# A change to a kernel

A Trainium2 kernel in Tile. Each change is traced through the code before it is run; then its result is given, and at the end why.

## The inputs

The reference program's inputs, by name, type and shape:

~~~text
x: float32 [1, 512, 512]
ctx_1024: float32 [1, 8192, 512]
itok_BxS_0_4095: int32 [1, 512]
itok_BxS2_1_4095: int32 [1, 8192]
L0_xattn_W_q: float32 [512, 512]
L0_xattn_b_q: float32 [512]
L0_xattn_W_kv: float32 [512, 1024]
L0_xattn_b_kv: float32 [1024]
L0_xattn_W_o: float32 [512, 512]
L0_xattn_b_o: float32 [512]
L0_attn_w_qkv: float32 [512, 1536]
L0_attn_w_o: float32 [512, 512]
L0_attn_log_scale: float32 [16]
L0_ffn_router_w: float32 [32, 512]
L0_ffn_router_bias: float32 [32]
L0_ffn_gate_w: float32 [32, 128, 512]
L0_ffn_up_w: float32 [32, 128, 512]
L0_ffn_down_w: float32 [32, 512, 128]
L0_ffn_sgate_w: float32 [512, 512]
L0_ffn_sup_w: float32 [512, 512]
L0_ffn_sdown_w: float32 [512, 512]
~~~

## The kernel

This version passes the check below. Parts that the changes do not touch are left out, as marked.

~~~python
import numpy as np
import concourse.bass as bass
import concourse.bacc as _bacc
import concourse.tile as tile
from concourse import mybir
from concourse.bass_utils import run_bass_kernel_spmd
F32 = mybir.dt.float32
F32R = mybir.dt.float32r
F16 = mybir.dt.float16
I32 = mybir.dt.int32
U32 = mybir.dt.uint32
AF = mybir.ActivationFunctionType
# ... lines 13 to 19 stand in the diff
T2 = 8192
H = 16
BT = 256
NB = T2 // BT
E = 32
SCALE = float(1.0 / np.sqrt(32.0))
MROW = 64.0
TWO_PI_1 = 6.28125
TWO_PI_2 = float(np.floor((2 * np.pi - TWO_PI_1) * 2.0**20) / 2.0**20)
TWO_PI_3 = float(np.float32(2 * np.pi - TWO_PI_1 - TWO_PI_2))
INV_2PI = float(np.float32(1 / (2 * np.pi)))
MAGIC = 12582912.0
PI_LO = 3.1415925
HALF_PI = float(np.float32(np.pi / 2))
LN2_HI = 0.693359375
LN2_LO = float(np.float32(np.log(2.0) - 0.693359375))
ZEROS_IM = (14.134725142, 21.022039639, 25.01085758, 30.424876126, 32.935061588, 37.586178159,
            40.918719012, 43.327073281, 48.005150881, 49.773832478, 52.970321478, 56.446247697,
            59.347044003, 60.831778525, 65.112544048, 67.079810529)
C_ID = 0
# ... lines 40 to 52 stand in the diff
R_ONE = 128
R_SLOT = 256
R_END = 384
def _consts():
    c = np.zeros((128, C_END), np.float32)
    p = np.arange(128)
    c[:, C_ID:C_ID + 128] = np.eye(128)
    m = np.arange(32)
    for j in range(4):
        c[:, C_EJ + 32 * j:C_EJ + 32 * j + 32] = (m % 4 == j)[None, :]
        c[:, C_SEL + 128 * j:C_SEL + 128 * j + 128] = p[:, None] == (32 * (p // 32) + j)[None, :]
    rope = np.float32(1) / (10000.0 ** (np.arange(0, 32, 2) / 32)).astype(np.float32)
    gamma = np.asarray(ZEROS_IM, np.float32)
# ... lines 66 to 71 stand in the diff
    p = np.arange(128)
# ... lines 73 to 79 stand in the diff
    p = np.arange(128)
    r = np.zeros((128, R_END), np.float16)
    r[:, R_LT:R_LT + 128] = p[:, None] < p[None, :]
    r[:, R_ONE:R_ONE + 128] = 1
    r[:, R_SLOT:R_SLOT + 128] = p[None, :] + 1
# ... lines 85 to 90 stand in the diff
    return r
def _mask():
    p = np.arange(128)
    return np.concatenate([np.where(p[:, None] > p[None, :], -30000.0, 0.0), np.eye(128)], 1).astype(np.float16)
# ... lines 95 to 97 left out
KORDER = (0, 1, 2, 3, 0, 1)
QORDER = (0, 1, 0, 1, 2, 3)
class _Bufs:
    def __init__(self, pool, bufs):
        self.pool, self.bufs = pool, bufs
    def tile(self, shape, dtype, **kw):
        kw.setdefault("bufs", self.bufs)
        return self.pool.tile(shape, dtype, **kw)
class Kernel:
    def __init__(self, tc, nc, t, nb=NB, dbg=None):
        self.tc, self.nc, self.t, self.nb, self.dbg = tc, nc, t, nb, dbg or {}
        self.least = 1.0e-30
        self.rings, self.ring_pools = [], []
    def pool(self, name, bufs=1, side="left", space=None):
        kw = {} if space is None else {"space": space}
        return self.tc.tile_pool(name=name, bufs=bufs, side=side, reuse_waits="tile", **kw)
    def split(self, hi, lo, src, lo_eng=None, hi_eng=None):
        nc = self.nc
        if hi_eng is None:
            nc.scalar.copy(hi, src)
        else:
            hi_eng.tensor_copy(hi, src)
        (lo_eng or nc.vector).tensor_tensor(lo, src, hi if hi.dtype == F16 else hi.bitcast(F32), ALU.subtract)
    def mm3(self, out, terms, start=True, stop=True):
        n = len(terms)
        for i, (lh, ll, rh, rl) in enumerate(terms):
# ... lines 124 to 142 stand in the diff
        mv = pool.tile([128, n, 2], F32, tag="ln_mv", name="ln_mv", bufs=2)
        for i, x in enumerate(xs):
            st = pool.tile([128, 6], F32, tag="ln_st", name="ln_st", bufs=2)
            nc.vector.bn_stats(st[:], x)
            nc.vector.bn_aggr(mv[:, i, :], st[:])
        v = pool.tile([128, 3, n], F32, tag="ln_v", name="ln_v", bufs=2)
        v, y, w = v[:, 0, :], v[:, 1, :], v[:, 2, :]
        nc.vector.tensor_scalar(v, mv[:, :, 1], 1e-5, None, ALU.add)
        nc.vector.tensor_scalar(y.bitcast(I32), v.bitcast(I32), 1, None, ALU.logical_shift_right)
        nc.vector.tensor_scalar(y.bitcast(I32), y.bitcast(I32), -1.0, float(0x5F3759DF), ALU.mult, ALU.add)
        for _ in range(3):
            nc.vector.tensor_tensor(w, y, y, ALU.mult)
            nc.vector.scalar_tensor_tensor(w, w, -0.5, v, ALU.mult, ALU.mult)
            nc.vector.scalar_tensor_tensor(y, w, 1.5, y, ALU.add, ALU.mult)
        return [(mv[:, i, 0:1], y[:, i:i + 1]) for i in range(n)]
    def lnT_chunk(self, c, xh, xl, x, pool, psum, tag, stats=None):
        nc = self.nc
        xn = pool.tile([128, 512], F32, tag="xn", name="xn", bufs=2)
        mean, rstd = stats or self.ln_stats([x], pool)[0]
        nc.vector.tensor_scalar(xn[:], x, mean, rstd, ALU.subtract, ALU.mult)
        ps = psum.tile([128, 4, 128], F32, tag=tag, name="lnT")
        for kc in range(4):
            nc.tensor.transpose(ps[:, kc, :], xn[:, kc * 128:(kc + 1) * 128], self.ident)
        q = slice(c * 128, c * 128 + 128)
        self.split(xh[:, :, q], xl[:, :, q], ps[:])
    def prep(self, raw):
        hi = self.cpool.tile([128, 4, BT], F32R, tag="chi", name="chi")
        lo = self.cpool.tile([128, 4, BT], F32R, tag="clo", name="clo")
        for i in (0, 2):
            self.nc.scalar.copy(hi[:, i:i + 2, :], raw[:, i:i + 2, :])
        self.nc.vector.tensor_tensor(lo[:], raw[:], hi[:].bitcast(F32), ALU.subtract)
        return hi, lo
    def kpiece(self, c, kab, x, pool, w, bias, n=BT):
        hi, lo = c
        ps = pool.tile([128, 512], F32, tag="proj", name="kps")
        self.mm3(ps[:, :n], [(w[0][:, kc, x * 128:x * 128 + 128], w[1][:, kc, x * 128:x * 128 + 128],
                              hi[:, kc, :], lo[:, kc, :]) for kc in range(4)])
        self.nc.scalar.activation(kab[:, x // 2, x % 2, :], ps[:, :n], AF.Identity, bias=bias[:, x:x + 1])
    def krot(self, kab, cs, out, n=BT):
        for _ in self.krot_steps(kab, cs, out, n):
            pass
    def krot_steps(self, kab, cs, out, n=BT):
        nc = self.nc
        cos = cs[:, 0:1, :].unsqueeze(1).to_broadcast([128, 2, 2, n])
# ... lines 187 to 205 stand in the diff
            self.nc.sync.dma_start(dst[16 * r:16 * r + 16, heads, :], v[x])
    def load_raw(self, b):
# ... lines 208 to 217 stand in the diff
        if half == 0:
            st[cc] = st["pool"].tile([128, 512], F32, tag="proj", name="vps")
        ps, t = st[cc], slice(cc * 128, cc * 128 + 128)
        self.mm3(ps[:], [(hi[:, kc, t], lo[:, kc, t], self.wv[0][:, kc, :], self.wv[1][:, kc, :])
                         for kc in ((0, 1), (2, 3))[half]], start=half == 0, stop=half == 1)
        if half == 1:
            v = self.vpool.tile([128, 512], F32, tag="v", name="v", bufs=8)
            self.nc.scalar.copy(v[:], ps[:])
            st.setdefault("v", []).append(v)
    def build(self):
        tc, nc, t = self.tc, self.nc, self.t
# ... lines 229 to 244 stand in the diff
            self.attn(False)
            self.moe()
            flag = top.tile([1, 1], I32, name="flag")
            with self.pool("fin") as fin, self.pool("finp", space=PSUM) as finp:
# ... lines 249 to 260 left out
    def load_split(self, pool, staging, name, tag, lo_eng=None, n=512, pieces=1, hi_eng=None):
        nc = self.nc
        tags = tag if isinstance(tag, tuple) else (tag + "h", tag + "l")
        hi = pool.tile([128, 4, n], F32R, tag=tags[0], name=name + "_hi")
        lo = pool.tile([128, 4, n], F32R, tag=tags[1], name=name + "_lo")
        step = 4 // pieces
        for i in range(pieces):
            s = slice(i * step, (i + 1) * step)
            raw = staging[0].tile([128, step, n], F32, tag=staging[1], name=name + "_raw", bufs=staging[2])
            nc.sync.dma_start(raw[:], self.t[name][:, s, :])
            self.split(hi[:, s, :], lo[:, s, :], raw[:], lo_eng, hi_eng)
        return hi, lo
    def xattn(self):
        tc, nc, t = self.tc, self.nc, self.t
        nb = self.nb
        left = self.pool("att")
        att = left.__enter__()
        right = [self.pool("proj", side="right")]
        self.wp = self.cpool = self.kpool = wp = right[0].__enter__()
        self.vpool = att
# ... lines 281 to 359 stand in the diff
            pvc = self.pool("pv", space=PSUM)
            pvp = pvc.__enter__()
            spc = self.pool("sp", 3, space=PSUM)
            spp = spc.__enter__()
            acc = lp.tile([128, 16, 512], F32, name="acc")
            pvs = [pvp.tile([128, 512], F32, name=f"pv{j}") for j in range(4)]
            nch = nb * 2
# ... lines 367 to 375 left out
            def sum_mm(j, src, last):
                for c in range(4):
# ... lines 378 to 388 stand in the diff
                    kab = self.kpool.tile([128, 2, 2, BT], F32, tag="kab", name="kab", bufs=2)
                    st = {"pool": projp}
                    cur, curcs = nxt, css[tgt]
                elif right[0] is not None:
                    right[0].__exit__(None, None, None)
                    right[0] = None
                    psl = projp.tile([128, 512], F32, tag="proj", name="psl")
                    self.open_qkv()
# ... lines 397 to 403 stand in the diff
                    cc, j = divmod(u, 4)
                    P = lp.tile([128, 4, 512], F32, tag="P", name="P", bufs=3)
                    def s_mm(jj):
                        h = 4 * j + jj
                        ps = spp.tile([128, 512], F32, tag="s", name="s")
                        nc.tensor.matmul(ps[:], kst[0:98, h, cc * 128:cc * 128 + 128], qst[0:98, h, :],
# ... lines 410 to 429 left out
                        if j == 3:
                            sum_mm(j, lambda c: acc[:, 4 * j + c, :], False)
# ... lines 432 to 437 stand in the diff
                            if u == 3:
                                sc = self.dpool.tile([256, 4, BT], F16, tag="ks", name="ks", bufs=3)
                                steps = self.krot_steps(kab, curcs, sc[:].rearrange("(g p) x t -> p g x t", p=128))
                                pend = (sc, ksts[tgt % 3])
# ... lines 442 to 445 left out
                        if u == 2 and tgt + 1 < nb:
                            nxt = self.prep(raw)
# ... lines 448 to 451 left out
            ms = tc.manual_schedule()
# ... lines 453 to 496 left out
    def load_qkv(self, lo_eng=None, hi_eng=None):
        nc = self.nc
        self.wqkv = tuple(self.aw.tile([128, 4, 1536], F32R, name="wqkv" + s) for s in "hl")
        for kc in range(4):
            for s in range(3):
                raw = self.ow.tile([128, 1, 512], F32, tag="st", name="wqkv_raw", bufs=2)
# ... lines 503 to 532 stand in the diff
        ps, xn = {}, {}
        def residual(c):
            ps[c] = psum.tile([128, 512], F32, tag=tags[c // 2], name="o")
            nc.tensor.matmul(ps[c][:], self.ident, res[:, c, :], start=True, stop=False)
        def project(c):
            q = slice(c * 128, c * 128 + 128)
            self.mm3(ps[c][:], [(oh[:, j, q], ol[:, j, q], w[0][:, j, :], w[1][:, j, :]) for j in range(4)],
                     start=False)
            nc.scalar.copy(res[:, c, :], ps[c][:])
        def rows_of(c, stats):
            xn[c] = pool.tile([128, 512], F32, tag=rows[0], name="xn", bufs=rows[1])
# ... lines 544 to 568 left out
    def attn(self, gen):
# ... lines 570 to 574 left out
        at = atc.__enter__()
        x = xp.tile([128, 4, 512], F32, name="xres")
        bo = xp.tile([128, 512], F32, name="bo")
        self.cst3 = xp.tile([128, C_END3], F32, name="cst3")
# ... lines 579 to 581 left out
        order = tc.manual_schedule()
# ... lines 583 to 586 left out
        qst = at.tile([128, 16, 512], F16, name="qst2")
        kst = at.tile([128, 16, 512], F16, name="kst2")
        vs = at.tile([128, 4, 512], F32, name="v2")
        mk = at.tile([128, 256], F16, name="mk")
        mask, id16 = mk[:, 0:128], mk[:, 128:256]
# ... lines 592 to 605 stand in the diff
                nc.vector.tensor_scalar(k0[:, ab, :], heads, tk[:, ab, 0:1], None, ALU.mult)
            ps = psum.tile([128, 512], F32, tag=tag, name="ref2", bufs=4 if tag == "o" else 1)
            for ab in range(2):
                nc.tensor.matmul(ps[0:8, :], k0[:, ab, :], tq[:, ab, :], start=ab == 0, stop=ab == 1)
            rw = at.tile([8, 512], F16, tag="rw", name="rw2")
            nc.scalar.activation(rw[:], ps[0:8, :], AF.Copy, scale=-1.0 / MROW)
            nc.sync.dma_start(qst[96:97, 8 * g:8 * g + 8, :], rw[:])
        with self.pool("atps", 2, space=PSUM) as psp:
            qk = {}
            def project(g, w, half):
                if half == 0:
                    qk[g, w] = psp.tile([128, 2, 512], F32, tag="qk", name="qk")
                tk = slice(half * 256, half * 256 + 256)
                for ab in range(2):
                    o = w * 512 + (g * 2 + ab) * 128
                    self.mm3(qk[g, w][:, ab, tk], [(wh[:, kc, o:o + 128], wl[:, kc, o:o + 128],
                                                    xh[:, kc, tk], xl[:, kc, tk]) for kc in range(4)])
            tr = {}
            def turn(c, xn):
                tr[c] = psp.tile([128, 4, 128], F32, tag="o", name="lnT", bufs=4)
                for kc in range(4):
                    nc.tensor.transpose(tr[c][:, kc, :], xn[:, kc * 128:(kc + 1) * 128], self.ident)
                q = slice(c * 128, c * 128 + 128)
                nc.scalar.copy(xh[:, :, q], tr[c][:])
            def low(c):
# ... lines 631 to 636 stand in the diff
            if not gen:
                self.check(0)
            if "x1" in self.dbg and not gen:
                nc.sync.dma_start(self.dbg["x1"], x[:])
            self.owc.__exit__(None, None, None)
            def rotate(g, w):
                ps = qk[g, w]
                cos = cs[:, g:g + 1, :].to_broadcast([128, 2, 512])
                sin = cs[:, 2 + g:3 + g, :].to_broadcast([128, 2, 512])
                t1 = (at if g else aq).tile([128, 2, 512], F32, tag=f"t1{g}", name="t1", bufs=2)
                t2 = aq.tile([128, 2, 512], F32, tag="t2", name="t2")
                nc.vector.tensor_tensor(t1[:], ps[:], cos, ALU.mult)
                nc.vector.tensor_tensor(t2[:], ps[:], sin, ALU.mult)
                nc.vector.tensor_tensor(t1[:, 0, :], t1[:, 0, :], t2[:, 1, :], ALU.subtract)
                nc.vector.tensor_tensor(t1[:, 1, :], t1[:, 1, :], t2[:, 0, :], ALU.add)
                return t1
            def spread(g, w, t1):
                late = g == 1 and w == 1
                hl = (at if late else aq).tile([128, 2, 2, 512], F16, tag="hl2", name="hl2", bufs=1 if late else 2)
# ... lines 656 to 671 left out
            tk = rotate(0, 1)
# ... lines 673 to 683 left out
            tk = rotate(1, 1)
# ... lines 685 to 695 left out
                        ps = gmp.tile([128, 512], F32, tag="proj", name="m2ps")
# ... lines 697 to 735 left out
                pv[j] = pvp.tile([128, 512], F32, tag="pv", name="pv2")
# ... lines 737 to 758 left out
    def open_o(self, name, bufs=2):
# ... lines 760 to 762 left out
        self.wo = tuple(ow.tile([128, 4, 512], F32R, name=name + "_" + n) for n in "hl")
        raws = []
        for s in range(4):
            raws.append(ow.tile([128, 512], F32, tag="st", name=name + "_raw", bufs=bufs))
# ... lines 767 to 777 left out
    def put_rows(self, m, qst, pool, psum):
        nc = self.nc
        mt = psum.tile([128, 512], F32, tag="proj", name="mt")
# ... lines 781 to 785 left out
        md = self.dpool.tile([16, 2, 512], F16, tag="md", name="md")
        nc.sync.dma_start(md[:], mh[:])
        nc.sync.dma_start(qst[96:98, :, :], md[:].rearrange("h r q -> r h q"))
    def xattn_general(self):
        tc, nc, t = self.tc, self.nc, self.t
        with (self.pool("gatt") as gp, self.pool("genp", 2, space=PSUM) as pp):
            self.kpool = self.vpool = gp
# ... lines 793 to 799 stand in the diff
            nc.vector.memset(m[:], -3.0e38)
            wkc = self.pool("gwk")
            wk = wkc.__enter__()
            self.wk = self.load_split(wk, (wk, "st", 1), "wk", "wk", pieces=4)
            self.wv = self.load_split(wk, (wk, "st", 1), "wv", "wv", pieces=4)
            def keys(b):
# ... lines 806 to 813 stand in the diff
                    self.kpiece(c, kab, x, pp, self.wk, self.bk)
                sc = self.dpool.tile([256, 4, BT], F16, tag="gks", name="gks")
                self.krot(kab, cs, sc[:].rearrange("(g p) x t -> p g x t", p=128))
                self.stack(sc[:], kst, KORDER)
                return c
            with tc.For_i(0, self.nb, 1) as b:
# ... lines 820 to 822 left out
                        ps = pp.tile([128, 512], F32, tag="proj", name="gms")
# ... lines 824 to 832 left out
            with tc.For_i(0, self.nb, 1) as b:
# ... lines 834 to 839 left out
                for j in range(4):
                    pv = pp.tile([128, 512], F32, tag="gpv", name="gpv")
                    for cc in range(2):
                        P = gp.tile([128, 4, 512], F32, tag="P", name="gP")
                        for jj in range(4):
                            ps = pp.tile([128, 512], F32, tag="proj", name="gs")
# ... lines 846 to 852 left out
                        for jj in range(4):
                            nc.tensor.matmul(psl[32 * jj:32 * jj + 32, :],
                                             self.cst[:, C_EJ + 32 * j:C_EJ + 32 * j + 32], P[:, jj, :],
                                             start=cc == 0 and j == 0, stop=cc == 1 and j == 3)
                    nc.vector.tensor_tensor(pvo[:, j, :], pvo[:, j, :], pv[:], ALU.add)
                nc.vector.tensor_tensor(pls[:], pls[:], psl[:], ALU.add)
            wkc.__exit__(None, None, None)
            self.open_qkv()
# ... lines 861 to 884 stand in the diff
            self.wq_next = 0
        pool = self.pool(f"ring{len(self.rings)}", side=side)
        self.rings.append(pool.__enter__())
        self.ring_pools.append(pool)
    def load_ring(self):
        for _ in range(RING[len(self.rings) - 1]):
# ... lines 891 to 909 left out
    def moe(self):
# ... lines 911 to 915 left out
        order = tc.manual_schedule()
        order.__enter__()
        self.open_ring("left")
        with self.pool("mo") as mo, self.pool("mop", 2, space=PSUM) as mp:
            rw = mo.tile([128, 4, 32], F32, name="rw")
# ... lines 921 to 933 left out
            def shared_gu(k):
                gu = []
                for i in range(2):
                    gu.append(mp.tile([128, 512], F32, tag="a", name="sgu"))
# ... lines 938 to 1041 left out
            def floats():
                pad = mo.tile([128, 2, 48], F32, name="pad")
                nc.gpsimd.memset(pad[:], 0.0)
                X = mo.tile([128, 4, 32], F32, name="X")
# ... lines 1046 to 1065 left out
                slot = mo.tile([128, 4, 32], F32, name="slot")
# ... lines 1067 to 1228 left out
                ps = fp.tile([128, 4, 128], F32, tag="t2", name="lnT")
# ... lines 1230 to 1240 left out
            rw = ff.tile([128, 4, 32], F32, name="rw")
# ... lines 1242 to 1274 left out
                tmp = ff.tile([128, 32], F32, tag="tmp", name="tmp", bufs=2)
# ... lines 1276 to 1329 left out
def layout(x, ctx_1024, itok_BxS_0_4095, itok_BxS2_1_4095, L0_xattn_W_q, L0_xattn_b_q, L0_xattn_W_kv,
# ... lines 1331 to 1337 left out
    sg, su, sd = (a(v).reshape(-1, 512) for v in (L0_ffn_sgate_w, L0_ffn_sup_w, L0_ffn_sdown_w))
    def ex(w):
        return w.reshape(w.shape[0], 128, 4, 128).transpose(0, 3, 2, 1).reshape(w.shape[0], 128, 512)
    we = np.stack([ex(g), ex(u), d.transpose(0, 2, 1)], 2)
    ws = np.stack([ex(sg.reshape(4, 128, 512)), ex(su.reshape(4, 128, 512)), sd.T.reshape(4, 128, 512)], 2)
    return {
        "cst": _consts(), "cst2": _consts2(), "cst3": _consts3(), "rows": _rows(), "mask": _mask(), "route": _route(),
# ... lines 1345 to 1351 stand in the diff
        "wo": _kc(a(L0_xattn_W_o)), "bo": a(L0_xattn_b_o).reshape(1, 512),
        "wqkv": _kc(np.concatenate([_perm_pair(wqkv[:, :512]), _perm_pair(wqkv[:, 512:1024]), wqkv[:, 1024:]], 1)),
        "wao": _kc(a(L0_attn_w_o)),
        "ls": np.ascontiguousarray(np.repeat(a(L0_attn_log_scale).reshape(2, 8), 16, axis=1).T),
        "rw": _kc(np.ascontiguousarray(a(L0_ffn_router_w).T)), "rb": a(L0_ffn_router_bias).reshape(1, 32),
        "we": np.ascontiguousarray(we), "ws": np.ascontiguousarray(ws),
# ... lines 1358 to 1369 left out
~~~

## The check

Each version is built for the chip and then run in the instruction-level simulator with its race detector on. The run must end, and the outputs must be finite and agree with the reference within bounds. A version can fail by a data race, a semaphore race, a deadlock, NaN or inf, wrong values, a read of memory that it has not written, or a refusal by the build. The simulator fills memory that was never written with NaN and refuses most reads of bytes that still belong to an earlier tile. Tile gives a tile its slot at its first write; tiles of one tag take their slots in the order in which the code first writes them, while other ready work may be reordered; a deadlock over slots is found when the kernel is built.

## Change 1, to the kernel above

~~~diff
--- before.py
+++ after.py
@@ -13,7 +13,7 @@
 ALU = mybir.AluOpType
 AX = mybir.AxisListType
 PSUM = bass.MemoryType.PSUM
-ENGINES = {mybir.EngineType.PE}
+ENG = mybir.EngineType
 DRAM = bass.MemoryType.DRAM
 D = 512
 S = 512
@@ -40,13 +40,13 @@
 C_EJ = 128
 C_SEL = C_EJ + 128
 C_FREQ = C_SEL + 512
-C_END = C_FREQ + 4
+C_HEAD = C_FREQ + 4
+C_END = C_HEAD + 8
 C_IOTA = 0
 C_ALT = C_IOTA + 32
 C_PART = C_ALT + 32
 C_TOK = C_PART + 4
-C_HEAD = C_TOK + 4
-C_END3 = C_HEAD + 8
+C_END3 = C_TOK + 4
 NFLOAT = 8
 NSLOT = E + NFLOAT
 R_LT = 0
@@ -66,6 +66,7 @@
     c[:, C_FREQ] = rope[p % 16]
     c[:, C_FREQ + 1] = (np.float32(1.0) / (gamma / gamma[0]))[p % 16]
     c[:, C_FREQ + 2] = HALF_PI
+    c[:, C_HEAD:C_HEAD + 8] = p[:, None] // 16 == np.arange(8)[None, :]
     return c
 def _consts3():
     c = np.zeros((128, C_END3), np.float32)
@@ -73,7 +74,6 @@
     c[:, C_IOTA:C_IOTA + 32] = np.arange(32)[None, :]
     c[:, C_ALT:C_ALT + 32] = (E - 1) * 128 - 128 * np.arange(32)[None, :]
     c[:, C_PART] = p
-    c[:, C_HEAD:C_HEAD + 8] = p[:, None] // 16 == np.arange(8)[None, :]
     c[:, C_TOK:C_TOK + 4] = p[:, None] + 128 * np.arange(4)[None, :]
     return c
 def _route():
@@ -85,6 +85,9 @@
     return r
 def _consts2():
     return np.ascontiguousarray(np.broadcast_to(np.arange(512, dtype=np.float32), (128, 512)))
+def _sel():
+    p = np.arange(128)
+    return (p[:, None] == p[None, :] % 16).astype(np.float32)
 def _rows():
     r = np.zeros((4, 8192), np.float16)
     r[2:4] = MROW
@@ -124,19 +127,29 @@
             self.nc.tensor.matmul(out, lh, rh, start=start and i == 0, stop=False)
             self.nc.tensor.matmul(out, lh, rl, start=False, stop=False)
             self.nc.tensor.matmul(out, ll, rh, start=False, stop=stop and i == n - 1)
-    def sincos(self, cos, sin, ang, pool, tag, n, eng):
+    def fma(self, eng, out, a, c, b, tmp):
+        if eng is self.nc.vector:
+            eng.scalar_tensor_tensor(out, a, c, b, ALU.mult, ALU.add)
+        else:
+            eng.tensor_scalar(tmp, a, c, None, ALU.mult)
+            eng.tensor_tensor(out, tmp, b, ALU.add)
+    def reduce_angle(self, ang, k, eng, tmp=None):
+        for _ in self.reduce_steps(ang, k, eng, tmp):
+            pass
+    def reduce_steps(self, ang, k, eng, tmp):
+        eng.tensor_scalar(k, ang, INV_2PI, MAGIC, ALU.mult, ALU.add)
+        eng.tensor_scalar(k, k, MAGIC, None, ALU.subtract)
+        for c in (TWO_PI_1, TWO_PI_2, TWO_PI_3):
+            self.fma(eng, ang, k, -c, ang, tmp)
+            yield
+    def sincos(self, cos, sin, ang, k):
         nc = self.nc
-        k = pool.tile([128, n], F32, tag=tag, name="sc_k")
         hp = self.cst[:, C_FREQ + 2:C_FREQ + 3]
-        eng.tensor_scalar(k[:], ang, INV_2PI, MAGIC, ALU.mult, ALU.add)
-        eng.tensor_scalar(k[:], k[:], MAGIC, None, ALU.subtract)
-        for c in (TWO_PI_1, TWO_PI_2, TWO_PI_3):
-            eng.scalar_tensor_tensor(ang, k[:], -c, ang, ALU.mult, ALU.add)
-        nc.scalar.activation(k[:], ang, AF.Abs)
-        nc.scalar.activation(cos, k[:], AF.Sin, bias=hp, scale=-0.5)
+        nc.scalar.activation(k, ang, AF.Abs)
+        nc.scalar.activation(sin, k, AF.Sin, bias=hp, scale=-0.5)
         nc.scalar.activation(ang, ang, AF.Sin, scale=0.5)
-        eng.scalar_tensor_tensor(sin, ang, 2.0, cos, ALU.mult, ALU.mult)
-        nc.scalar.activation(cos, k[:], AF.Sin, bias=hp, scale=-1.0)
+        nc.scalar.activation(cos, k, AF.Sin, bias=hp, scale=-1.0)
+        nc.vector.scalar_tensor_tensor(sin, ang, 2.0, sin, ALU.mult, ALU.mult)
     def ln_stats(self, xs, pool):
         nc = self.nc
         n = len(xs)
@@ -187,19 +200,20 @@
         sin = cs[:, 1:2, :].unsqueeze(1).to_broadcast([128, 2, 2, n])
         t1 = self.kpool.tile([128, 2, 2, n], F32, tag="t1", name="t1")
         t2 = self.kpool.tile([128, 2, 2, n], F32, tag="t2", name="t2")
+        self.rot = t1
         nc.vector.tensor_tensor(t1[:], kab[:], cos, ALU.mult)
         yield
         nc.vector.tensor_tensor(t2[:], kab[:], sin, ALU.mult)
         yield
         nc.vector.tensor_tensor(t1[:, :, 0, :], t1[:, :, 0, :], t2[:, :, 1, :], ALU.subtract)
+        hl = self.kpool.tile([128, 2, 2, 2, n], F16, tag="hl", name="hl", bufs=2)
+        nc.scalar.copy(hl[:, :, 0, 0, :], t1[:, :, 0, :])
         nc.vector.tensor_tensor(t1[:, :, 1, :], t1[:, :, 1, :], t2[:, :, 0, :], ALU.add)
+        nc.scalar.copy(hl[:, :, 0, 1, :], t1[:, :, 1, :])
         yield
-        hl = self.kpool.tile([128, 2, 2, 2, n], F16, tag="hl", name="hl", bufs=2)
-        for g in range(2):
-            nc.scalar.copy(hl[:, g, 0], t1[:, g])
         nc.vector.tensor_tensor(hl[:, :, 1], t1[:], hl[:, :, 0], ALU.subtract)
-        for g in range(2):
-            nc.sync.dma_start(out[:, g], hl[:, g].rearrange("p a b n -> p (a b) n"))
+        self.hl = hl
+        nc.sync.dma_start(out, hl[:].rearrange("p g a b n -> p g (a b) n"))
     def stack(self, src, dst, order, heads=slice(0, 16)):
         v = src.rearrange("(h i) x t -> x i h t", i=16)
         for r, x in enumerate(order):
@@ -208,10 +222,9 @@
         raw = self.cpool.tile([128, 4, BT], F32, tag="raw", name="raw")
         self.nc.sync.dma_start(raw[:], self.t["ctx"][b * 128:b * 128 + 128])
         return raw
-    def load_cs(self, b, eng=None):
+    def load_cs(self, b):
         cs = self.cpool.tile([128, 2, BT], F32, tag="cs", name="cs", bufs=3)
-        for g in range(8):
-            (eng or self.nc.gpsimd).dma_start(cs[16 * g:16 * g + 16, :, :], self.cs16[:, :, b * BT:(b + 1) * BT])
+        self.nc.gpsimd.dma_start(cs[:], self.csd[b].unsqueeze(0).to_broadcast([8, 16, 2, BT]))
         return cs
     def vpiece(self, c, cc, half, st):
         hi, lo = c
@@ -229,16 +242,15 @@
         with (self.pool("top") as top, tc.tile_pool(name="dram", bufs=1, space=DRAM) as dpool):
             self.dpool = dpool
             cst = top.tile([128, C_END], F32, name="cst")
-            nc.scalar.dma_start(cst[:], t["cst"])
             self.cst = cst
             self.ident = cst[:, C_ID:C_ID + 128]
             self.bias = top.tile([128, 12], F32, name="bias")
             nc.scalar.dma_start(self.bias[:], t["xb"])
             self.bk, self.bq, self.bv = self.bias[:, 0:4], self.bias[:, 4:8], self.bias[:, 8:12]
             self.good = top.tile([128, 3], F32, name="good")
-            self.qd = dpool.tile([256, 4, 512], F16, name="qd")
-            self.cs16 = dpool.tile([16, 2, T2], F32, name="cs16")
-            self.acs = dpool.tile([128, 4, 512], F32, name="acs")
+            self.qd = [dpool.tile([256, 4, 256], F16, name=f"qd{i}") for i in range(2)]
+            self.csd = dpool.tile([NB, 16, 2, BT], F32, name="csd")
+            self.acs = dpool.tile([128, 2, 512], F32, name="acs")
             self.xattn()
             if "stop" in self.dbg:
                 return
@@ -281,79 +293,175 @@
         qst = att.tile([128, 16, 512], F16, name="qst")
         ksts = [att.tile([128, 16, BT], F16, name=f"kst{i}") for i in range(3)]
         self.cpool = _Bufs(wp, 2)
-        with self.pool("pro") as pro, self.pool("prop", 4, space=PSUM) as prop:
-            pos = pro.tile([128, 1280], I32, tag="s4", name="pos")
-            nc.gpsimd.dma_start(pos[:, 0:768], t["ypos"][0:1, 0:768].to_broadcast([128, 768]))
-            nc.gpsimd.dma_start(pos[:, 768:1280], t["xpos"].to_broadcast([128, 512]))
-            x = []
-            def load_x(c):
-                x.append(pro.tile([128, 512], F32, tag="s0", name="x", bufs=4))
-                nc.sync.dma_start(x[c][:], t["x"][:, c, :])
-            load_x(0)
-            load_x(1)
-            raws = {}
-            load_x(2)
-            load_x(3)
-            self.wk = self.load_split(wp, (pro, "s5", 2), "wk", "wk", pieces=2)
-            raws[0] = self.load_raw(0)
-            chunks = {0: self.prep(raws[0])}
-            stats = self.ln_stats([xc[:] for xc in x], pro)
-            xh = pro.tile([128, 4, 512], F32R, tag="s6", name="xh")
-            xl = pro.tile([128, 4, 512], F32R, tag="s7", name="xl")
-            for c in range(4):
-                self.lnT_chunk(c, xh, xl, x[c][:], pro, prop, "proj", stats[c])
-            ang = pro.tile([128, 1280], F32, tag="s3", name="ang")
-            nc.vector.tensor_scalar(ang[:], pos[:], self.cst[:, C_FREQ:C_FREQ + 1], None, ALU.mult)
-            csa = pro.tile([128, 2, 1280], F32, tag="s2", name="csa")
-            self.sincos(csa[:, 0, :], csa[:, 1, :], ang[:], pro, "s4", 1280, nc.vector)
-            csq = csa[:, :, 768:1280]
-            css = {b: csa[:, :, b * BT:b * BT + BT] for b in range(3)}
-            blocks = {}
-            def project(b):
-                kab = self.kpool.tile([128, 2, 2, BT], F32, tag="kab", name="kab", bufs=2)
+        ms = tc.manual_schedule(engines={ENG.PE, ENG.SP, ENG.Activation})
+        ms.__enter__()
+        order = tc.manual_schedule(engines={ENG.DVE, ENG.Pool})
+        order.__enter__()
+        with self.pool("pro") as pro, self.pool("prop", 6, space=PSUM) as prop:
+            def load_w(name):
+                tiles = []
+                for kc in range(4):
+                    raw = att.tile([128, 512], F32, tag="v", name=name, bufs=8)
+                    nc.sync.dma_start(raw[:], t[name][:, kc, :])
+                    tiles.append(raw)
+                return tiles
+            raws = {0: self.load_raw(0)}
+            wkr = load_w("wk")
+            posq = pro.tile([128, 768], I32, tag="s6", name="posq")
+            nc.gpsimd.dma_start(posq[:, 0:512], t["xpos"].to_broadcast([128, 512]))
+            nc.gpsimd.dma_start(posq[:, 512:768], t["ypos"][0:1, 0:256].to_broadcast([128, 256]))
+            nc.sync.dma_start(self.cst[:], t["cst"])
+            x = load_w("x")
+            raws[1] = self.load_raw(1)
+            wqr = load_w("wq")
+            pos = [pro.tile([128, 512], I32, tag="s4", name="pos", bufs=2) for _ in range(2)]
+            for i in range(2):
+                nc.sync.dma_start(pos[i][:], t["ypos"][:, i * 512:i * 512 + 512])
+            nc.sync.dma_start(qst[97:98, :, :], t["rows"][0:1, :].rearrange("o (h q) -> o h q", q=512))
+            for kk in ksts:
+                nc.sync.dma_start(kk[96:98, :, :], t["rows"][2:4, 0:4096].rearrange("o (h q) -> o h q", q=BT))
+            kw = self.cst[:, C_FREQ:C_FREQ + 1]
+            self.wk = tuple(wp.tile([128, 4, 512], F32R, tag="wk" + n, name="wk" + n) for n in "hl")
+            self.wv = tuple(wp.tile([128, 4, 512], F32R, tag="wv" + n, name="wv" + n) for n in "hl")
+            wq = tuple(pro.tile([128, 4, 512], F32R, name="wq" + n) for n in "hl")
+            def split_w(w, raw, lo_eng=None):
+                for kc in range(4):
+                    self.split(w[0][:, kc, :], w[1][:, kc, :], raw[kc][:], lo_eng)
+            blocks, kabs = {}, {}
+            def pieces(key, chunk, w, bias):
+                pool, kw = (pro, {"tag": "kab1"}) if key == 1 else (self.kpool, {"tag": "kab", "bufs": 2})
+                kabs[key] = pool.tile([128, 2, 2, BT], F32, name="kab", **kw)
                 for xx in range(4):
-                    self.kpiece(chunks[b], kab, xx, prop, self.wk, self.bk)
+                    self.kpiece(chunk, kabs[key], xx, prop, w, bias)
+                    yield
+            def pieces_k(b):
+                return pieces(b, chunks[b], self.wk, self.bk)
+            def rotate(b, cs):
                 sc = self.dpool.tile([256, 4, BT], F16, tag="ks", name="ks", bufs=3)
-                self.krot(kab, css[b], sc[:].rearrange("(g p) x t -> p g x t", p=128))
-                self.stack(sc[:], ksts[b % 3], KORDER)
-            def project_v(b):
+                self.krot(kabs[b], cs, sc[:].rearrange("(g p) x t -> p g x t", p=128))
+                return sc
+            def pieces_v(b):
                 st = {"pool": prop}
                 for cc in range(2):
                     for half in range(2):
                         self.vpiece(chunks[b], cc, half, st)
+                        yield
                 blocks[b] = st["v"]
-            project(0)
-            wq = self.load_split(pro, (pro, "s5", 2), "wq", ("s3", "s4"), nc.gpsimd, pieces=2)
-            qv = self.qd[:].rearrange("(g p) x t -> p g x t", p=128)
-            for half in range(2):
+            def run(*gens):
+                for gen in gens:
+                    for _ in gen:
+                        pass
+            def pieces_q(half):
                 tk = slice(half * 256, half * 256 + 256)
-                kab = self.kpool.tile([128, 2, 2, BT], F32, tag="kab", name="qab", bufs=2)
-                for xx in range(4):
-                    self.kpiece((xh[:, :, tk], xl[:, :, tk]), kab, xx, prop, wq, self.bq)
-                self.krot(kab, csq[:, :, tk], qv[:, :, :, tk])
-            self.stack(self.qd[:], qst, QORDER)
-            nc.sync.dma_start(qst[97:98, :, :], t["rows"][0:1, :].rearrange("o (h q) -> o h q", q=512))
-            for k in ksts:
-                nc.sync.dma_start(k[96:98, :, :], t["rows"][2:4, 0:4096].rearrange("o (h q) -> o h q", q=BT))
-            for b in range(1, min(3, nb)):
-                chunks[b] = self.prep(self.load_raw(b))
-                project(b)
-                if b == 1:
-                    self.wv = self.load_split(wp, (pro, "s5", 2), "wv", "wv", nc.gpsimd, pieces=2)
-                    project_v(0)
-                project_v(b)
-            for h in range(16):
+                return pieces(("q", half), (xh[:, :, tk], xl[:, :, tk]), wq, self.bq)
+            def rotate_q(half):
+                tk = slice(half * 256, half * 256 + 256)
+                return self.krot_steps(kabs["q", half], csq[:, :, tk],
+                                       self.qd[half][:].rearrange("(g p) x t -> p g x t", p=128))
+            def shifts(half, hl):
+                tk = slice(half * 256, half * 256 + 256)
                 ps = prop.tile([128, 512], F32, tag="proj", name="ref")
-                nc.tensor.matmul(ps[96:97, :], ksts[0][0:96, h, 0:1], qst[0:96, h, :], start=True, stop=True,
-                                 tile_position=(0, 96))
-                if h % 2:
-                    nc.vector.tensor_scalar(qst[96:97, h, :], ps[96:97, :], -1.0 / MROW, None, ALU.mult)
-                else:
-                    nc.scalar.activation(qst[96:97, h, :], ps[96:97, :], AF.Copy, scale=-1.0 / MROW)
-            self.tables(pro)
-            if nb > 3:
-                css[3] = self.load_cs(3)
-                nxt = self.prep(self.load_raw(3))
+                for g in range(2):
+                    for ab in range(2):
+                        nc.tensor.matmul(ps[0:16, 0:256], k0[:, g, ab, :], hl[:, g, 0, ab, :],
+                                         start=g + ab == 0, stop=g + ab == 2)
+                rw = pro.tile([16, 256], F16, tag="rw", name="rw", bufs=2)
+                nc.scalar.activation(rw[:], ps[0:16, 0:256], AF.Copy, scale=-1.0 / MROW)
+                nc.sync.dma_start(qst[96:97, :, tk], rw[:])
+            def table(i):
+                eng = (nc.gpsimd, nc.vector)[i]
+                ang = (pro.tile([128, 768], F32, tag="s5", name="ang") if i else
+                       pro.tile([128, 512], F32, tag="s3", name="ang"))[:, 0:512]
+                eng.tensor_scalar(ang, pos[i][:], kw, None, ALU.mult)
+                k = pro.tile([128, 512], F32, tag="s4", name="angk", bufs=2)
+                csk = pro.tile([128, 2, 512], F32, tag="csk", name="csk")
+                yield from self.reduce_steps(ang, k[:], eng, csk[:, 0, :])
+                self.sincos(csk[:, 0, :], csk[:, 1, :], ang, k[:])
+                for j in range(2):
+                    nc.gpsimd.dma_start(self.csd[:].rearrange("(g j) i s c -> j g i s c", j=4)[2 * i + j],
+                                        csk[:, :, j * BT:j * BT + BT])
+            chunks = {0: self.prep(raws[0])}
+            split_w(self.wk, wkr)
+            pk = pieces_k(0)
+            next(pk)
+            next(pk)
+            stats = self.ln_stats([xc[:] for xc in x], pro)
+            chunks[1] = self.prep(raws[1])
+            next(pk)
+            split_w(wq, wqr, nc.gpsimd)
+            run(pk)
+            for c in range(4):
+                nc.vector.tensor_scalar(x[c][:], x[c][:], stats[c][0], stats[c][1], ALU.subtract, ALU.mult)
+            raws[2] = self.load_raw(2)
+            wvr = load_w("wv")
+            angq = pro.tile([128, 768], F32, tag="s5", name="angq")
+            csq = pro.tile([128, 2, 768], F32, name="csq")
+            nc.vector.tensor_scalar(angq[:], posq[:], kw, None, ALU.mult)
+            kq = pro.tile([128, 768], F32, tag="s6", name="angkq")
+            self.reduce_angle(angq[:], kq[:], nc.vector)
+            run(pieces_k(1))
+            xh = pro.tile([128, 4, 512], F32R, name="xh")
+            xl = pro.tile([128, 4, 512], F32R, name="xl")
+            for c in range(4):
+                ps = prop.tile([128, 4, 128], F32, tag="proj", name="lnT")
+                for kc in range(4):
+                    nc.tensor.transpose(ps[:, kc, :], x[c][:, kc * 128:kc * 128 + 128], self.ident)
+                self.split(xh[:, :, c * 128:c * 128 + 128], xl[:, :, c * 128:c * 128 + 128], ps[:])
+            self.sincos(csq[:, 0, :], csq[:, 1, :], angq[:], kq[:])
+            tables = [table(i) for i in range(2)]
+            next(tables[0])
+            pq = pieces_q(0)
+            next(pq)
+            next(pq)
+            split_w(self.wv, wvr, nc.gpsimd)
+            run(pq)
+            sc0 = rotate(0, csq[:, :, 512:768])
+            k0 = pro.tile([128, 2, 2, 16], F16, name="k0")
+            nc.vector.memset(k0[:], 0.0)
+            for g in range(2):
+                for ab in range(2):
+                    nc.vector.tensor_scalar(k0[:, g, ab, 8 * g:8 * g + 8], self.cst[:, C_HEAD:C_HEAD + 8],
+                                            self.rot[:, g, ab, 0:1], None, ALU.mult)
+            self.stack(sc0[:], ksts[0], KORDER)
+            run(pieces_q(1), rotate_q(0))
+            hl = [self.hl]
+            raws[3] = self.load_raw(3)
+            self.stack(self.qd[0][:], qst[:, :, 0:256], QORDER)
+            pv = pieces_v(0)
+            next(pv)
+            next(pv)
+            shifts(0, hl[0])
+            turn = rotate_q(1)
+            for _ in range(3):
+                next(turn)
+            run(pv, turn, tables[0])
+            css = {1: self.load_cs(1)}
+            hl.append(self.hl)
+            self.stack(self.qd[1][:], qst[:, :, 256:512], QORDER)
+            pv = pieces_v(1)
+            next(pv)
+            next(pv)
+            shifts(1, hl[1])
+            chunks[2] = self.prep(raws[2])
+            for _ in range(3):
+                next(tables[1])
+            run(pv)
+            pk = pieces_k(2)
+            next(pk)
+            run(tables[1])
+            for b in (2, 3):
+                css[b] = self.load_cs(b)
+            warm = pro.tile([128, 1], F32, name="warm")
+            nc.scalar.activation(warm[:], self.cst[:, C_FREQ:C_FREQ + 1], AF.Exp)
+            run(pk)
+            sc1 = rotate(1, css[1])
+            nxt = self.prep(raws[3])
+            run(pieces_v(2))
+            raws[4] = self.load_raw(4)
+            self.stack(sc1[:], ksts[1], KORDER)
+            sc2 = self.dpool.tile([256, 4, BT], F16, tag="ks", name="ks", bufs=3)
+            turn = self.krot_steps(kabs[2], css[2], sc2[:].rearrange("(g p) x t -> p g x t", p=128))
+        order.__exit__(None, None, None)
         with self.pool("loop") as lp:
             pj = self.pool("projp", space=PSUM, side="right")
             projp = pj.__enter__()
@@ -378,11 +486,18 @@
                     nc.tensor.matmul(psl[32 * c:32 * c + 32, :], self.cst[:, C_EJ + 32 * j:C_EJ + 32 * j + 32],
                                      src(c), start=sums[c] == 0, stop=last)
                     sums[c] += 1
+            self.attn_angles(lp)
             prev = None
             pend = None
-            ms = tc.manual_schedule(engines=ENGINES)
-            ms.__enter__()
             for b in range(nb):
+                if b == 1:
+                    ms.__exit__(None, None, None)
+                    ms = tc.manual_schedule(engines={ENG.PE, ENG.SP})
+                    ms.__enter__()
+                if b == max(nb - 4, 0):
+                    ms.__exit__(None, None, None)
+                    ms = tc.manual_schedule(engines={ENG.PE})
+                    ms.__enter__()
                 tgt = b + 3
                 has = tgt < nb
                 if has:
@@ -397,7 +512,7 @@
                     self.open_o("wo")
                     self.load_qkv(nc.gpsimd, nc.vector)
                 if tgt + 1 < nb:
-                    raw = self.load_raw(tgt + 1)
+                    raw = self.load_raw(tgt + 1) if b else raws[4]
                     css[tgt + 1] = self.load_cs(tgt + 1)
                 kst = ksts[b % 3]
                 for u in range(8):
@@ -432,6 +547,10 @@
                     if pend is not None and u == 2:
                         self.stack(pend[0][:], pend[1], KORDER)
                         pend = None
+                    if b == 0:
+                        next(turn, None)
+                    if b == 0 and u == 7:
+                        self.stack(sc2[:], ksts[2], KORDER)
                     if has:
                         if u < 4:
                             self.kpiece(cur, kab, u, projp, self.wk, self.bk)
@@ -503,30 +622,22 @@
                 nc.sync.dma_start(raw[:, 0, :], self.t["wqkv"][:, kc, s * 512:s * 512 + 512])
                 d = slice(s * 512, s * 512 + 512)
                 self.split(self.wqkv[0][:, kc, d], self.wqkv[1][:, kc, d], raw[:, 0, :], lo_eng, hi_eng)
-    def tables(self, pool):
+    def attn_angles(self, pool):
         nc, t = self.nc, self.t
-        pos = pool.tile([128, 1024], I32, tag="s3", name="cpos")
-        for g in range(8):
-            nc.gpsimd.dma_start(pos[16 * g:16 * g + 16, :], t["ypos"][g:g + 1, :].to_broadcast([16, 1024]))
-        ang = pool.tile([128, 1024], F32, tag="s4", name="cang")
-        nc.vector.tensor_scalar(ang[:], pos[:], self.cst[:, C_FREQ:C_FREQ + 1], None, ALU.mult)
-        cs = pool.tile([128, 2, 1024], F32, tag="s6", name="ccs")
-        self.sincos(cs[:, 0, :], cs[:, 1, :], ang[:], pool, "s3", 1024, nc.vector)
-        for g in range(8):
-            nc.gpsimd.dma_start(self.cs16[:, :, g * 1024:g * 1024 + 1024], cs[16 * g:16 * g + 16, :, :])
         ls = pool.tile([128, 2], F32, name="ls")
         nc.gpsimd.dma_start(ls[:], t["ls"])
-        apos = pool.tile([128, 512], F32, tag="xn", name="apos", bufs=2)
+        apos = pool.tile([128, 512], F32, tag="xn", name="apos")
         nc.gpsimd.dma_start(apos[:], t["cst2"])
         es = pool.tile([128, 2], F32, name="es")
-        self.exp_exact(es, ls, pool)
-        ang = pool.tile([128, 2, 512], F32, tag="s4", name="aang")
+        self.exp_exact(es, ls, pool, nc.gpsimd)
         for g in range(2):
-            nc.vector.tensor_scalar(ang[:, g, :], apos[:], self.cst[:, C_FREQ + 1:C_FREQ + 2], es[:, g:g + 1],
-                                    ALU.mult, ALU.mult)
-        cs = pool.tile([128, 2, 1024], F32, tag="s7", name="acs_sb")
-        self.sincos(cs[:, 0, :], cs[:, 1, :], ang[:].rearrange("p g t -> p (g t)"), pool, "s3", 1024, nc.vector)
-        nc.gpsimd.dma_start(self.acs[:].rearrange("p (c g) t -> p c (g t)", c=2), cs[:])
+            for half in range(2):
+                c = slice(half * 256, half * 256 + 256)
+                ang, k, tmp = (pool.tile([128, 256], F32, tag="aa" + n, name="aa" + n) for n in "akt")
+                nc.gpsimd.tensor_scalar(ang[:], apos[:, c], self.cst[:, C_FREQ + 1:C_FREQ + 2], es[:, g:g + 1],
+                                        ALU.mult, ALU.mult)
+                self.reduce_angle(ang[:], k[:], nc.gpsimd, tmp[:])
+                nc.gpsimd.dma_start(self.acs[:, g, c], ang[:])
     def oln(self, OT, w, res, pool, psum, turn, low, between=None, tags=("o", "o"), rows=("xn", 4)):
         nc = self.nc
         oh, ol = OT
@@ -592,14 +703,16 @@
         aqc = self.pool("atq")
         aq = aqc.__enter__()
         cs = aq.tile([128, 4, 512], F32, name="cs2")
-        nc.sync.dma_start(cs[:], self.acs[:])
+        ang = aq.tile([128, 2, 512], F32, tag="t10", name="ang2", bufs=2)
+        nc.sync.dma_start(ang[:], self.acs[:])
+        angk = aq.tile([128, 2, 512], F32, tag="t2", name="angk2")
         nc.sync.dma_start(mk[:], t["mask"])
         nc.sync.dma_start(qst[97:98, :, :], t["rows"][0:1, :].rearrange("o (h q) -> o h q", q=512))
         nc.sync.dma_start(kst[96:98, :, :], t["rows"][2:4, :].rearrange("o (h q) -> o h q", q=512))
         xh = aq.tile([128, 4, 512], F32R, name="xh2")
         xl = aq.tile([128, 4, 512], F32R, name="xl2")
         wh, wl = self.wqkv
-        heads = self.cst3[:, C_HEAD:C_HEAD + 8]
+        heads = self.cst[:, C_HEAD:C_HEAD + 8]
         def refs(g, tq, tk, psum, tag):
             k0 = at.tile([128, 2, 8], F32, tag="k0", name="k0", bufs=2)
             for ab in range(2):
@@ -631,6 +744,7 @@
                 q = slice(c * 128, c * 128 + 128)
                 nc.vector.tensor_tensor(xl[:, :, q], tr[c][:], xh[:, :, q].bitcast(F32), ALU.subtract)
             def first_half():
+                self.sincos(cs[:, 0:2, :], cs[:, 2:4, :], ang[:], angk[:])
                 project(0, 0, 0)
                 project(0, 1, 0)
             self.oln(self.OT, self.wo, x, aq, _Bufs(psp, 4), turn, low, first_half)
@@ -793,7 +907,8 @@
             self.cpool = _Bufs(gp, 1)
             qst = gp.tile([128, 16, 512], F16, name="gqst")
             kst = gp.tile([128, 16, BT], F16, name="gkst")
-            self.stack(self.qd[:], qst, QORDER)
+            for half in range(2):
+                self.stack(self.qd[half][:], qst[:, :, half * 256:half * 256 + 256], QORDER)
             nc.sync.dma_start(kst[96:98, :, :], t["rows"][2:4, 0:4096].rearrange("o (h q) -> o h q", q=BT))
             m = gp.tile([128, 4, 16], F32, name="gm_run")
             mb = gp.tile([128, 4, 16], F32, name="gm_blk")
@@ -806,8 +921,8 @@
                 raw = self.cpool.tile([128, 4, BT], F32, tag="raw", name="raw")
                 nc.sync.dma_start(raw[:], t["ctx"][bass.ds(b * 128, 128), :, :])
                 cs = self.cpool.tile([128, 2, BT], F32, tag="cs", name="cs")
-                for g in range(8):
-                    nc.sync.dma_start(cs[16 * g:16 * g + 16, :, :], self.cs16[:, :, bass.ds(b * BT, BT)])
+                src = self.csd[bass.ds(b, 1), :, :, :].to_broadcast([8, 16, 2, BT])
+                nc.sync.dma_start(cs[:], src)
                 c = self.prep(raw)
                 kab = self.kpool.tile([128, 2, 2, BT], F32, tag="kab", name="kab")
                 for x in range(4):
@@ -861,24 +976,23 @@
             self.open_o("wo")
             self.load_qkv()
             self.OT = self.norm_split(pvo, pls, self.ow, pp, "proj", self.bv)
-    def exp_exact(self, out, x, pool):
-        nc = self.nc
+    def exp_exact(self, out, x, pool, eng):
         shp = list(x.shape)
         k = pool.tile(shp, F32, name="ex_k")
         r = pool.tile(shp, F32, name="ex_r")
-        nc.vector.tensor_scalar(k[:], x[:], float(np.float32(1 / np.log(2.0))), MAGIC, ALU.mult, ALU.add)
-        nc.vector.tensor_scalar(k[:], k[:], MAGIC, None, ALU.subtract)
-        nc.vector.scalar_tensor_tensor(r[:], k[:], -LN2_HI, x[:], ALU.mult, ALU.add)
-        nc.vector.scalar_tensor_tensor(r[:], k[:], -LN2_LO, r[:], ALU.mult, ALU.add)
+        eng.tensor_scalar(k[:], x[:], float(np.float32(1 / np.log(2.0))), MAGIC, ALU.mult, ALU.add)
+        eng.tensor_scalar(k[:], k[:], MAGIC, None, ALU.subtract)
+        self.fma(eng, r[:], k[:], -LN2_HI, x[:], out[:])
+        self.fma(eng, r[:], k[:], -LN2_LO, r[:], out[:])
         co = [1 / 5040, 1 / 720, 1 / 120, 1 / 24, 1 / 6, 0.5, 1.0]
-        nc.vector.tensor_scalar(out[:], r[:], 1 / 40320, co[0], ALU.mult, ALU.add)
+        eng.tensor_scalar(out[:], r[:], 1 / 40320, co[0], ALU.mult, ALU.add)
         for c in co[1:] + [1.0]:
-            nc.vector.tensor_tensor(out[:], out[:], r[:], ALU.mult)
-            nc.vector.tensor_scalar(out[:], out[:], c, None, ALU.add)
-        nc.vector.tensor_scalar(k[:], k[:], 127.0, 8388608.0, ALU.add, ALU.mult)
+            eng.tensor_tensor(out[:], out[:], r[:], ALU.mult)
+            eng.tensor_scalar(out[:], out[:], c, None, ALU.add)
+        eng.tensor_scalar(k[:], k[:], 127.0, 8388608.0, ALU.add, ALU.mult)
         ki = pool.tile(shp, I32, name="ex_ki")
-        nc.vector.tensor_copy(ki[:], k[:])
-        nc.vector.tensor_tensor(out[:], out[:], ki[:].bitcast(F32), ALU.mult)
+        eng.tensor_copy(ki[:], k[:])
+        eng.tensor_tensor(out[:], out[:], ki[:].bitcast(F32), ALU.mult)
     def open_ring(self, side):
         if not self.rings:
             self.ring = {}
@@ -1345,7 +1459,7 @@
         "x": _kc(a(x)[0]),
         "ctx": np.ascontiguousarray(a(ctx_1024)[0].reshape(NB, BT, 4, 128).transpose(0, 3, 2, 1)
                                     .reshape(NB * 128, 4, BT)),
-        "xpos": a(itok_BxS_0_4095).reshape(1, S), "ypos": a(itok_BxS2_1_4095).reshape(8, 1024),
+        "xpos": a(itok_BxS_0_4095).reshape(1, S), "ypos": np.repeat(a(itok_BxS2_1_4095).reshape(8, 1024), 16, axis=0),
         "wq": _kc(_perm_half(a(L0_xattn_W_q))), "wk": _kc(_perm_half(wkv[:, :512])), "wv": _kc(wkv[:, 512:]),
         "xb": np.ascontiguousarray(np.concatenate([col(_perm_half(bkv[:512])), col(_perm_half(a(L0_xattn_b_q))),
                                                    col(bkv[512:])], 1)),
~~~

### Trace

1. Hunks in order.
- `ENG` replaces `ENGINES`. `C_HEAD` moves from `cst3` to `cst`, so `C_END` = 780. `_sel` is added.
- `fma`, `reduce_steps` and a new `sincos` are added.
- `krot_steps` makes its fp16 copies earlier and issues one DMA; it also sets `self.rot` and `self.hl`.
- `load_cs` reads `csd`. `qd` becomes two halves, and `acs` becomes [128,2,512] angles.
- The prologue is rewritten under manual schedules: tags `v`, `s3` to `s6`, `csk`, `kab1`, `proj`.
- The loop gets `attn_angles(lp)`, schedule switches, `raws[4]` and `turn`.
- `attn` computes sines from `acs`. The general path reads `qd` and `csd`. `exp_exact` takes an engine. `ypos` becomes [128,1024].

2. Constants: who writes `cst` before its first read? `nc.sync.dma_start(self.cst[:], t["cst"])` comes before `kw`, the transposes and the `C_HEAD` reads in program order. `heads` now reads `self.cst`, and `_consts` fills those columns. `cst3` keeps `C_TOK` at the same offset. Closed.

3. `sincos` values. Abs goes to k, sin = Sin(hp - k/2), ang = Sin(ang/2), cos = Sin(hp - k), sin = 2·ang·sin. With |ang| ≤ π this is cos(a) and 2 sin(a/2)cos(a/2). The scratch and outputs are distinct. `fma` on `nc.gpsimd` uses `tensor_scalar` and `tensor_tensor`, SBUF only, so the rule in the Trainium skill's PSUM page that GpSimd cannot touch PSUM is not broken.

4. Tag `v`, 8 slots of 2048 B. `wkr` takes 1-4 and `x` takes 5-8. `wqr` reuses `wkr` slots, which `split_w(self.wk, wkr)` frees. `wvr` can take the `wqr` slots, which `split_w(wq, wqr, nc.gpsimd)` frees, or the `x` slots, whose last readers are PE transposes written later. Does SP, held in order, block something that the transposes need? Before `wvr` SP has already issued raw 0, 1, 2, `wkr`, `cst`, `x`, `wqr` and `pos`. The transposes need normalised `x` on DVE, and PE first needs `pieces_k(1)`, fed by raw 1 and `wk`. None lies behind `wvr` on SP, so no cycle. Then v tiles of blocks 0 and 1 take the four slots that `wvr` leaves, and block 2 takes `wvr` slots after `split_w(self.wv, ...)`. Block 3 takes the last two.

5. Other rings.
- `raw`, 2 slots: raw 2 follows `prep(raws[0])`, raw 3 follows `prep(raws[1])`, raw 4 follows `prep(raws[2])`.
- `chi`/`clo`, 2 slots: chunk 2 comes after `run(pv)` of block 0, chunk 3 after `run(pv)` of block 1, and chunk 4 at b=0, u=2 after `pieces_v(2)`.
- `kab`, 2 slots: 0, q0, q1, 2, 3. q1 follows `rotate(0, ...)`, 2 follows `rotate_q(0)`, and 3 follows the q1 rotation. Block 1 has its own `kab1`.
- `cs`, 3 slots: 1, 2, 3, then 4 after `rotate(1, css[1])`, then 5 at b=1 after `turn` is finished.
- `s6`: `posq` is read into `angq` before `kq` is written. `s4`: `angk` follows the read of `pos[i]`. `s5`: table 1's angle follows the query `sincos`.
- `csk`: table 1 writes it after table 0's two DMAs, which Pool has already queued.

`wqr` asks for the `wkr` slots before `split_w(self.wk, wkr)` is written, but that split needs nothing that lies behind `wqr` on SP; all other requests for a slot come after a releasing reader in program order, so no slot cycle appears.

6. `turn` over b=0: `next(turn, None)` at u=0,1,2 gives the cos, sin and sub steps, and at u=3 the low part and DMA; later calls return None. Block 3's rotation is created at u==3 after that. `self.stack(sc2[:], ksts[2], KORDER)` at u=7 is before the b=2 reads. `pend` for block 3 targets `ksts[0]` and is stacked at b=1, u=2, after b=0 has used it. Good.

7. Tables: row 16g+i of `pos[i']` holds tokens 1024g + 512i' onward, so its halves are blocks 4g + 2i' + j. The view `"(g j) i s c -> j g i s c"` at `[2 * i + j]` is exactly those. For g=0 they are blocks 0,1 then 2,3; for g=7 they are 28,29 then 30,31. `load_cs(1)` follows table 0; `load_cs(2)` and `load_cs(3)` follow table 1. All 32 blocks are written before b=0 loads block 4.

8. Could a DMA of [128,2,256] against [8,16,2,256] be mis-addressed? The DMA page of the Trainium skill warns of SBUF patterns whose later dims step partitions. Here the SBUF side is the plain 128-row slice and the split dims are in DRAM, with equal element order and count. `rw` into `qst[96:97, :, tk]` is likewise 16×256 rows into one partition. Whether the builder compares shapes is not printed; `rw2` in the kernel already pairs [8,512] with [1,8,512].

9. Shifts. `self.rot` is block 0's t1, read on DVE into `k0` before `rotate_q(0)` rewrites t1. `k0` is memset whole first. Four matmuls: g+ab = 0,1,1,2, so start is on the first and stop on the last only. `hl[:, g, 0, ab, :]` is the high half of q. `hl[0]` is captured after rotation 0 and used before the third tile of tag `hl`; `self.hl` for half 1 is set when `run` finishes `turn`. Both halves of row 96 get written. A changed rounding of the shift moves only a softmax offset.

10. PSUM: `prop` has tag `proj` alone, 6 tiles of one bank each. The loop then has 1+4+3 = 8. Fits.

11. Space at the loop, in bytes per partition.
- top: 3136+64+32+32 = 3264.
- att: 16384+24576+16384 = 57344.
- proj pool: chi/clo 16384, raw 8192, cs 6144, kab 8192, t1/t2 8192, hl 8192, weights 32768 = 88064.
- lp: acc 32768, P 24576, `attn_angles` 2048+3072+160 = 62624.

The sum is 211296 against about 212,800, leaving about 1,500. Tiles in unprinted lines of `lp` could eat that; nothing printed does. The prologue: pro needs about 60832, on 148672, total 209504. Fits by about 3,300.

12. `attn`: `ang2` takes tag `t10` (2 slots) and `angk2` takes `t2`, same sizes as the rotation tiles. `first_half` runs `sincos` before `rotate` is called, so cs[:, 0:2] cos and cs[:, 2:4] sin match `cs[:, g:g + 1]` and `cs[:, 2 + g:3 + g]`. `acs` is fully written: g and half cover 2×512. In the general path `qd` halves land in columns 0-255 and 256-511, and `csd` is broadcast over 8.

13. Schedules: `order` closes inside `ms`, and `ms` is swapped at b=1 and b=28. SP in order through b=27 only issues loads and stacks whose producers come earlier in the code.

14. No printed line leads to a failure. The riskiest new access is `wvr`, which may take the `x` slots while SP is in order, closed by everything the transposes need being issued ahead of it. The remaining doubt is the about 1,500 bytes at the loop and the builder's view of unequal DMA shapes. The forecast is a pass.

Verdict before the run: it passes the check (chance of passing: 72 in 100).

### Result

The version passed the check.

## Why change 1 passed

A near version deadlocked:

~~~text
DeadlockException: Deadlock detected!
Tile csk_341 (needed by I-346, InstTensorScalarPtr from kernel.py::134) is waiting for a slot of tag 'csk' (without tag= or offset=, a tile's tag is its name) of pool 'pro' (bufs=1); all of that tag's slots are held by csk_329.
If the tiles on a line above must be live at the same time, raise bufs= for their tag or give some of them another tag.
  line 1467, in kernel: with tile.TileContext(nc) as tc:
~~~

From that version to this one (the hunks that bear on the fault; 6 others are left out):

~~~diff
--- before.py
+++ after.py
@@ -135,8 +135,12 @@
             eng.tensor_tensor(out, tmp, b, ALU.add)
     def reduce_angle(self, ang, k, eng, tmp=None):
+        for _ in self.reduce_steps(ang, k, eng, tmp):
+            pass
+    def reduce_steps(self, ang, k, eng, tmp):
         eng.tensor_scalar(k, ang, INV_2PI, MAGIC, ALU.mult, ALU.add)
         eng.tensor_scalar(k, k, MAGIC, None, ALU.subtract)
         for c in (TWO_PI_1, TWO_PI_2, TWO_PI_3):
             self.fma(eng, ang, k, -c, ang, tmp)
+            yield
     def sincos(self, cos, sin, ang, k):
         nc = self.nc
@@ -367,11 +370,12 @@
                 nc.sync.dma_start(qst[96:97, :, tk], rw[:])
             def table(i):
-                ang = pro.tile([128, 512], F32, tag="s3", name="ang", bufs=2)
+                eng = (nc.gpsimd, nc.vector)[i]
+                ang = (pro.tile([128, 768], F32, tag="s5", name="ang") if i else
+                       pro.tile([128, 512], F32, tag="s3", name="ang"))[:, 0:512]
+                eng.tensor_scalar(ang, pos[i][:], kw, None, ALU.mult)
+                k = pro.tile([128, 512], F32, tag="s4", name="angk", bufs=2)
                 csk = pro.tile([128, 2, 512], F32, tag="csk", name="csk")
-                nc.gpsimd.tensor_scalar(ang[:], pos[i][:], kw, None, ALU.mult)
-                k = pro.tile([128, 512], F32, tag="s4", name="angk", bufs=2)
-                self.reduce_angle(ang[:], k[:], nc.gpsimd, csk[:, 0, :])
-                yield
-                self.sincos(csk[:, 0, :], csk[:, 1, :], ang[:], k[:])
+                yield from self.reduce_steps(ang, k[:], eng, csk[:, 0, :])
+                self.sincos(csk[:, 0, :], csk[:, 1, :], ang, k[:])
                 for j in range(2):
                     nc.gpsimd.dma_start(self.csd[:].rearrange("(g j) i s c -> j g i s c", j=4)[2 * i + j],
@@ -396,11 +395,10 @@
             raws[2] = self.load_raw(2)
             wvr = load_w("wv")
-            pk = pieces_k(1)
-            next(pk)
-            self.sincos(csq[:, 0, :], csq[:, 1, :], angq[:], kq[:])
-            run(pk)
-            tables = [table(i) for i in range(2)]
-            next(tables[0])
-            next(tables[1])
+            angq = pro.tile([128, 768], F32, tag="s5", name="angq")
+            csq = pro.tile([128, 2, 768], F32, name="csq")
+            nc.vector.tensor_scalar(angq[:], posq[:], kw, None, ALU.mult)
+            kq = pro.tile([128, 768], F32, tag="s6", name="angkq")
+            self.reduce_angle(angq[:], kq[:], nc.vector)
+            run(pieces_k(1))
             xh = pro.tile([128, 4, 512], F32R, name="xh")
             xl = pro.tile([128, 4, 512], F32R, name="xl")
@@ -410,4 +408,7 @@
                     nc.tensor.transpose(ps[:, kc, :], x[c][:, kc * 128:kc * 128 + 128], self.ident)
                 self.split(xh[:, :, c * 128:c * 128 + 128], xl[:, :, c * 128:c * 128 + 128], ps[:])
+            self.sincos(csq[:, 0, :], csq[:, 1, :], angq[:], kq[:])
+            tables = [table(i) for i in range(2)]
+            next(tables[0])
             pq = pieces_q(0)
             next(pq)
@@ -423,8 +424,6 @@
                                             self.rot[:, g, ab, 0:1], None, ALU.mult)
             self.stack(sc0[:], ksts[0], KORDER)
-            next(tables[0], None)
-            css = {1: self.load_cs(1)}
-            run(pieces_q(1))
-            hl = [rotate_q(0)]
+            run(pieces_q(1), rotate_q(0))
+            hl = [self.hl]
             raws[3] = self.load_raw(3)
             self.stack(self.qd[0][:], qst[:, :, 0:256], QORDER)
@@ -433,10 +432,10 @@
             next(pv)
             shifts(0, hl[0])
-            run(pv)
-            next(tables[1], None)
-            for b in (2, 3):
-                css[b] = self.load_cs(b)
-            hl.append(rotate_q(1))
-            chunks[2] = self.prep(raws[2])
+            turn = rotate_q(1)
+            for _ in range(3):
+                next(turn)
+            run(pv, turn, tables[0])
+            css = {1: self.load_cs(1)}
+            hl.append(self.hl)
             self.stack(self.qd[1][:], qst[:, :, 256:512], QORDER)
             pv = pieces_v(1)
@@ -444,18 +443,23 @@
             next(pv)
             shifts(1, hl[1])
+            chunks[2] = self.prep(raws[2])
+            for _ in range(3):
+                next(tables[1])
+            run(pv)
+            pk = pieces_k(2)
+            next(pk)
+            run(tables[1])
+            for b in (2, 3):
+                css[b] = self.load_cs(b)
             warm = pro.tile([128, 1], F32, name="warm")
             nc.scalar.activation(warm[:], self.cst[:, C_FREQ:C_FREQ + 1], AF.Exp)
-            run(pv)
+            run(pk)
             sc1 = rotate(1, css[1])
-            run(pieces_k(2))
-            pv = pieces_v(2)
-            next(pv)
-            next(pv)
-            sc2 = rotate(2, css[2])
             nxt = self.prep(raws[3])
-            run(pv)
+            run(pieces_v(2))
             raws[4] = self.load_raw(4)
             self.stack(sc1[:], ksts[1], KORDER)
-            self.stack(sc2[:], ksts[2], KORDER)
+            sc2 = self.dpool.tile([256, 4, BT], F16, tag="ks", name="ks", bufs=3)
+            turn = self.krot_steps(kabs[2], css[2], sc2[:].rearrange("(g p) x t -> p g x t", p=128))
         order.__exit__(None, None, None)
         with self.pool("loop") as lp:
~~~

The most fragile place is tag `csk` in `table`: its tile has no `bufs`, so both tables share one slot. In the near version `next(tables[0])` and then `next(tables[1])` ran the whole `reduce_angle` of each table on `nc.gpsimd` with `csk[:, 0, :]` as `tmp`. Table 0's `sincos` and its two `nc.gpsimd.dma_start` calls, the last readers of its `csk`, came only at the later `next(tables[0], None)`. Pool was held in code order by `order`, so table 1's first write of `csk` stood in front of the reads that free the slot.

The message shows this: `csk_341`, needed by I-346, waits while `csk_329` holds the only slot. I-346, an InstTensorScalarPtr, is likely table 1's `eng.tensor_scalar(tmp, a, c, None, ALU.mult)` in `fma`, with `csk_329` likely table 0's tile. The rule comes from the message together with the stated slot rule: a tile takes its slot at its first write.

Here Pool is still held, but only `next(tables[0])` runs early. `run(pv, turn, tables[0])` writes table 0's `sincos` and DMAs before the first `next(tables[1])`. Also `eng = (nc.gpsimd, nc.vector)[i]` sends table 1 through `scalar_tensor_tensor`, which ignores `tmp`, so its `csk` is first written in `sincos`. Whether that choice alone would have sufficed is not run.

On a chip. No chip run of this version is shown, and a pass in the simulator leaves that open.

The trace in hindsight. Step 5 decided it: "table 1 writes it after table 0's two DMAs" is the order the near version lacked, though step 14 ranked `wvr` over `x` as riskier. Step 13 is false in "only issues loads and stacks": SP also issues `nc.sync.dma_start(out, hl[:]...)` and `nc.sync.dma_start(qst[96:97, :, tk], rw[:])`; their producers also come earlier in the code. The sums of step 11 recount to 211296 and 209504, leaving about 1,500 and 3,300 bytes. The pass settles its doubt about unprinted `lp` tiles and step 8's about unequal DMA shapes, for the build and simulator. Step 11 rested on left-out lines, step 8 on the builder's unprinted shape rule.

To carry over. When generators interleave work on an engine held in code order, check for each one-slot tag that the last reader of the earlier tile is written before the first write of the next, scratch uses such as `tmp` included.
